# A change to a kernel

A Trainium2 kernel in Tile for eight cores. Each change is traced through the code before it is run; then its result is given, and at the end why.

## The inputs

From the reference program:

~~~python
kernel_name = 'mk_prb_d2_jaxref_r8_1b3f9f'
~~~

The reference program's inputs, by name, type and shape, before any split over the cores:

~~~text
L0_attn_seq: bfloat16 [4, 256, 256]
L0_attn_w_norm: bfloat16 [256]
L0_attn_w_qkv: bfloat16 [256, 6144]
L0_attn_w_out: bfloat16 [2048, 256]
L0_attn_pm: bfloat16 [2, 32, 16, 64]
L0_ffn_weight: bfloat16 [256, 256]
L0_ffn_bias: bfloat16 [256]
L0_ffn_ln_gamma: bfloat16 [256]
L0_ffn_ln_beta: bfloat16 [256]
L1_attn_w_qkv: bfloat16 [2560, 256]
L1_attn_w_o: bfloat16 [256, 2048]
L1_ffn_w_fc: bfloat16 [1024, 256]
L1_ffn_w_proj: bfloat16 [256, 1024]
~~~

## The kernel

This version passes the check below.

~~~python
import contextlib
import numpy as np
import ml_dtypes
from concourse import mybir
import concourse.bass as bass
from concourse.libnrt import PhysicalAddress, get_dma_mask_from_physical, logical_to_physical_core_id
AF = mybir.ActivationFunctionType
ALU = mybir.AluOpType
AX = mybir.AxisListType
BF = mybir.dt.bfloat16
F32 = mybir.dt.float32
EPS32 = float(np.finfo(np.float32).eps)
def input_shard_spec():
    return {
        "L0_attn_seq": (("core_a", "core_b"), None, None),
        "L0_attn_w_out": (("core_a", "core_b", "hbm"), None),
        "L0_attn_pm": (None, ("core_a", "core_b", "hbm"), None, None),
        "L1_attn_w_o": (None, "hbm"),
    }
def _tables():
    i = np.arange(32, dtype=np.float64)
    inv = 1.0 / 10000.0 ** (2.0 * i / 64.0)
    ang = inv[:, None] * np.arange(256, dtype=np.float64)[None, :]
    c, s = np.cos(ang), np.sin(ang)
    J = np.zeros((128, 128))
    for m in range(128):
        J[m + 32 if m % 64 < 32 else m - 32, m] = 1.0 if m % 64 < 32 else -1.0
    t = np.concatenate([np.concatenate([c] * 4, 0), np.concatenate([-s, s, -s, s], 0), np.concatenate([s] * 4, 0), J], 1)
    return np.ascontiguousarray(t.astype(np.float32).astype(ml_dtypes.bfloat16))
def kernel(tc, ins, outs):
    nc = tc.nc
    with (
        tc.sbuf_pool(name="sb", bufs=1) as P,
        tc.sbuf_pool(name="wk", bufs=3) as W,
        tc.psum_pool(name="pbig", bufs=4) as PB,
        tc.psum_pool(name="pmm", bufs=3) as PM,
        tc.psum_pool(name="pfl", bufs=1) as PF,
    ):
        with tc.manual_schedule():
            _body(tc, nc, ins, outs[0], P, W, PB, PM, PF)
def _body(tc, nc, ins, out, P, W, PB, PM, PF):
    V, S, G, T = nc.vector, nc.scalar, nc.gpsimd, nc.tensor
    def bcast(ap, n):
        return ap.unsqueeze(2).to_broadcast([ap.shape[0], ap.shape[1], n])
    def fl(ap):
        n = len(ap.shape)
        return ap.rearrange("p a b -> p (a b)") if n == 3 else ap.rearrange("p a b c -> p (a b c)")
    def mm():
        return PM.tile([128, 512], F32, name="mmps", tag="mmps")
    def mmb():
        return PM.tile([128, 1024], BF, name="mmps", tag="mmps")
    def big():
        return PB.tile([128, 512], F32, name="big", tag="big")
    def bigb():
        return PB.tile([128, 1024], BF, name="big", tag="big")
    def fill(n, cols=512):
        for _ in range(n):
            T.matmul(fps[:, 0:cols], lhsT=ones[:, 0:128], rhs=ones[:, 0:cols], start=True, stop=True)
    ones = P.tile([128, 512], BF, name="ones")
    V.memset(ones[:, 0:128], 1.0)
    V.memset(ones[:, 128:512], 1.0)
    ident = P.tile([128, 128], BF, name="ident")
    G.affine_select(out=ident[:], in_=ones[:, 0:128], pattern=[[-1, 128]], compare_op=ALU.is_equal,
                    fill=0.0, base=0, channel_multiplier=1)
    nident = P.tile([128, 128], BF, name="nident")
    V.tensor_scalar(out=nident[:], in0=ident[:], scalar1=-1.0, scalar2=None, op0=ALU.mult)
    fps = PF.tile([128, 512], F32, name="fps")
    sme = P.tile([128, 8, 20], F32, name="sme")
    sm = P.tile([128, 20], F32, name="sm")
    every = P.tile([128, 2, 8, 256], BF, name="every")
    xs = P.tile([128, 2, 2, 256], BF, name="xs")
    tl = P.tile([128, 2, 256], BF, name="tl")
    tqT = P.tile([128, 2, 256], BF, name="tqT")
    vcol = P.tile([128, 6], F32, name="vcol")
    x = P.tile([128, 2, 256], BF, name="x")
    nc.sync.dma_start(out=x[:], in_=ins["L0_attn_seq"][0].rearrange("(n p) d -> p n d", p=128))
    pm = P.tile([4, 2, 128], BF, name="pm")
    nc.scalar.dma_start(out=pm[:], in_=ins["L0_attn_pm"].rearrange("k (c r) j e -> (k c) r (j e)", r=2)[:, :, 0:128])
    pid = nc.sync.partition_id()
    ph = pid % 2
    l0w = P.tile([128, 2, 256], BF, name="l0w")
    nc.scalar.dma_start(out=l0w[:], in_=ins["L0_ffn_weight"].rearrange("(n p) d -> p n d", p=128))
    wos = P.tile([128, 2, 256], BF, name="wos")
    nc.scalar.dma_start(out=wos[:], in_=ins["L0_attn_w_out"].rearrange("(n p) d -> p n d", p=128))
    wqs = P.tile([128, 2, 256], BF, name="wqs")
    nc.sync.dma_start(out=wqs[:], in_=ins["L0_attn_w_qkv"][:, bass.ds(pid * 256, 256)].rearrange("(n p) o -> p n o", p=128))
    fcs = P.tile([128, 2, 256], BF, name="fcs")
    nc.sync.dma_start(out=fcs[:, 0, :], in_=ins["L1_ffn_w_fc"][bass.ds(pid * 128, 128), :])
    nc.sync.dma_start(out=fcs[:, 1, :].rearrange("p (n c) -> p n c", n=2), in_=ins["L1_ffn_w_proj"][:, bass.ds(pid * 128, 128)].rearrange("(n p) c -> p n c", p=128))
    nc.scalar.preload_act_table_set("gelu_and_others")
    wqkv = ins["L1_attn_w_qkv"]
    wn = P.tile([128, 10, 256], BF, name="wn")
    nc.sync.dma_start(out=wn[:, 8:10, :], in_=wqkv[2048:2560, :].rearrange("(b h p) d -> h p b d", b=2, h=2)[bass.ds(ph, 1)].rearrange("h p b d -> (h p) b d"))
    nc.sync.dma_start(out=wn[:, 0:8, :], in_=wqkv[bass.ds(ph * 1024, 1024), :].rearrange("(n p) d -> p n d", p=128))
    vec = P.tile([6, 128], BF, name="vec")
    hm = P.tile([128, 4], F32, name="hm")
    V.memset(hm[:], -0.5)
    DK = P.tile([128, 2, 4], BF, name="DK")
    V.memset(DK[:], 0.0)
    DV = P.tile([128, 2, 5], BF, name="DV")
    V.memset(DV[:], 0.0)
    onesf = P.tile([128, 128], F32, name="onesf")
    V.memset(onesf[:], 1.0)
    PT = P.tile([41, 256], BF, name="PT")
    V.memset(PT[:], -1.0)
    V.memset(PT[32:41, :], 1.0)
    VA = P.tile([128, 2, 2, 65], BF, name="VA")
    V.memset(VA[:, :, :, 64:65], 1.0)
    hv = nc.vector.partition_id() % 2
    fill(6)
    l0T = mmb()
    for c in range(2):
        for n in range(2):
            T.transpose(l0T[:, c * 256 + n * 128:c * 256 + n * 128 + 128], l0w[:, n, c * 128:(c + 1) * 128], ident[:])
    wtg = P.tile([128, 2, 8, 256], BF, name="wtg")
    stack = contextlib.ExitStack()
    cc = stack.enter_context(tc.collective(replica_groups=[list(range(8))], shared_outs=[sme[:], wtg[:]], sems=3))
    recv = cc.sems
    Bm = P.tile([41, 256], BF, name="Bm")
    vecs = ["L0_attn_w_norm", "L0_ffn_ln_gamma", "L0_ffn_ln_beta"]
    def vload(j):
        G.dma_start(out=vec[2 * j:2 * j + 2, :], in_=ins[vecs[j]].rearrange("(n p) -> n p", p=128))
    for j in range(3):
        vload(j)
    st = P.tile([128, 2, 6], F32, name="st")
    mv = P.tile([128, 2, 2], F32, name="mv")
    for n in range(2):
        V.bn_stats(out=st[:, n, :], in_=x[:, n, :])
    for n in range(2):
        V.bn_aggr(out=mv[:, n, :], in_=st[:, n, :])
    dkv = P.tile([4, 2, 2, 64], BF, name="dkv")
    V.tensor_tensor(out=dkv[:, 0], in0=pm[:, :, 64:128], in1=pm[:, :, 0:64], op=ALU.subtract)
    V.tensor_tensor(out=dkv[:, 1], in0=pm[:, :, 64:128], in1=pm[:, :, 0:64], op=ALU.add)
    rr = P.tile([128, 2, 2], F32, name="rr")
    rw = P.tile([128, 2, 2], F32, name="rw")
    V.tensor_scalar(out=rw[:, 0, :], in0=mv[:, :, 1], scalar1=1.0 + EPS32, scalar2=EPS32 * 1e-5, op0=ALU.mult, op1=ALU.add)
    V.tensor_scalar(out=rw[:, 1, :], in0=mv[:, :, 1], scalar1=1.0 + 1e-5, scalar2=1e-10, op0=ALU.mult, op1=ALU.add)
    G.tensor_tensor(out=rr[:], in0=rw[:], in1=hm[:].rearrange("p (a b) -> p a b", a=2), op=ALU.pow)
    G.dma_start(out=Bm[40:41, :], in_=ins["L0_ffn_bias"].rearrange("(o d) -> o d", o=1))
    dps = bigb()
    for j in range(2):
        T.transpose(dps[:, j * 4:j * 4 + 4], dkv[:, j].rearrange("p a b -> p (a b)"), ident[0:4, 0:4])
    DKf, DVf = fl(DK[:]), fl(DV[:])
    V.tensor_copy(out=DKf[0:64, 0:8:6], in_=dps[0:64, 0:2])
    V.tensor_copy(out=DKf[64:128, 1:8:6], in_=dps[64:128, 0:2])
    V.tensor_copy(out=DVf[0:64, 0:10:7], in_=dps[0:64, 2:4])
    V.tensor_copy(out=DVf[64:128, 1:10:7], in_=dps[64:128, 2:4])
    V.tensor_copy(out=DVf[:, 4:10:5], in_=dps[:, 6:8])
    wqp = bigb()
    for c in range(2):
        for n in range(2):
            T.transpose(wqp[:, c * 256 + n * 128:c * 256 + n * 128 + 128], wqs[:, n, c * 128:(c + 1) * 128], ident[:])
    wqT = P.tile([128, 2, 256], BF, name="wqT")
    V.tensor_copy(out=fl(wqT[:]), in_=wqp[:, 0:512])
    junk = P.tile([128, 512], BF, name="junk")
    lacc = P.tile([128, 1], F32, name="lacc")
    S.activation(out=junk[:], in_=fl(l0w[:]), func=AF.Abs, accum_out=lacc[:])
    for j in range(2):
        S.activation(out=junk[:, 0:256], in_=fcs[:, j, :], func=AF.Abs, accum_out=sm[:, 18 + j:19 + j])
    lps = big()
    T.matmul(lps[:, 0:1], lhsT=onesf[:], rhs=lacc[:], start=True, stop=True)
    vps = bigb()
    T.transpose(vps[:, 0:6], vec[:], ident[0:6, 0:6])
    abp = big()
    for k in range(2):
        for c in range(2):
            T.matmul(abp[:, k * 4:k * 4 + 4], lhsT=wqT[:, c, k * 128:(k + 1) * 128], rhs=DK[:, c, :], start=(c == 0), stop=(c == 1))
    for k in range(2):
        for c in range(2):
            T.matmul(abp[:, 8 + k * 5:13 + k * 5], lhsT=wos[:, c, k * 128:(k + 1) * 128], rhs=DV[:, c, :], start=(c == 0), stop=(c == 1))
    nmr = P.tile([128, 2], F32, name="nmr")
    V.scalar_tensor_tensor(out=nmr[:], in0=mv[:, :, 0], scalar=-1.0, in1=rr[:, 1, :], op0=ALU.mult, op1=ALU.mult)
    V.tensor_scalar(out=xs[:, 0, 0, :], in0=x[:, 0, :], scalar1=mv[:, 0, 0:1], scalar2=rr[:, 0, 0:1], op0=ALU.subtract, op1=ALU.mult)
    lm = P.tile([128, 2], F32, name="lm")
    V.tensor_scalar(out=lm[:, 0:1], in0=lps[:, 0:1], scalar1=0.5 / 65536.0, scalar2=0.5e-5, op0=ALU.mult, op1=ALU.add)
    V.tensor_scalar(out=lm[:, 1:2], in0=lps[:, 0:1], scalar1=-0.5 / 65536.0, scalar2=-0.5e-5, op0=ALU.mult, op1=ALU.add)
    V.tensor_copy(out=vcol[:], in_=vps[:, 0:6])
    V.tensor_copy(out=sm[:, 0:18], in_=abp[:, 0:18])
    V.tensor_scalar(out=xs[:, 0, 1, :], in0=x[:, 1, :], scalar1=mv[:, 1, 0:1], scalar2=rr[:, 0, 1:2], op0=ALU.subtract, op1=ALU.mult)
    cc.remote_dma_broadcast_einops(sme[:], sm[:], remote_sem=recv[0], repeat="R p f -> S p R f")
    cc.wait_inc(recv[0], 16, acquire=[sme[:]])
    tab = P.tile([128, 896], BF, name="tab")
    G.dma_start(out=tab[:], in_=nc.inline_tensor(_tables(), name="ropetab")[:])
    woT = P.tile([128, 8, 256], BF, name="woT")
    for n in range(2):
        S.activation(out=xs[:, 1, n, :], in_=x[:, n, :], func=AF.Identity, scale=rr[:, 1, n:n + 1], bias=nmr[:, n:n + 1])
    tp = mmb()
    for n in range(2):
        for c in range(2):
            T.transpose(tp[:, c * 256 + n * 128:c * 256 + n * 128 + 128], xs[:, 0, n, c * 128:(c + 1) * 128], ident[:])
    tp2 = mmb()
    for n in range(2):
        for c in range(2):
            T.transpose(tp2[:, c * 256 + n * 128:c * 256 + n * 128 + 128], xs[:, 1, n, c * 128:(c + 1) * 128], ident[:])
    xrT = P.tile([128, 2, 128], BF, name="xrT")
    xfT = P.tile([128, 2, 256], BF, name="xfT")
    S.copy(out=xrT[:], in_=tp[:, 0:512].rearrange("p (c t two) -> p c t two", c=2, two=2)[:, :, :, 1])
    V.tensor_scalar(out=fl(tl[:]), in0=l0T[:, 0:512], scalar1=lm[:, 1:2], scalar2=None, op0=ALU.is_lt)
    V.scalar_tensor_tensor(out=fl(tqT[:]), in0=l0T[:, 0:512], scalar=lm[:, 0:1], in1=fl(tl[:]), op0=ALU.is_gt, op1=ALU.subtract)
    for c in range(2):
        S.activation(out=xfT[:, c, :], in_=tp2[:, c * 256:(c + 1) * 256], func=AF.Identity, scale=vcol[:, 2 + c:3 + c], bias=vcol[:, 4 + c:5 + c])
    wT = P.tile([128, 2, 1280], BF, name="wT")
    w2 = bigb()
    for k in range(2):
        for b in range(2):
            T.transpose(w2[:, k * 256 + b * 128:k * 256 + b * 128 + 128], wn[:, 8 + b, k * 128:(k + 1) * 128], ident[:])
    def w0trans(k):
        tile = bigb()
        for b in range(8):
            T.transpose(tile[:, b * 128:(b + 1) * 128], wn[:, b, k * 128:(k + 1) * 128], ident[:])
        return tile
    w0 = [w0trans(0)]
    AB = P.tile([128, 4, 40], BF, name="AB")
    sB = sme[:, :, 8:18].rearrange("p r (k h) -> p k r h", k=2)
    for k in range(2):
        V.tensor_scalar(out=AB[:, k, 0:32].rearrange("p (r h) -> p r h", h=4), in0=sme[:, :, k * 4:k * 4 + 4], scalar1=vcol[:, k:k + 1],
                        scalar2=None, op0=ALU.mult)
    V.tensor_scalar(out=AB[:, 2:4, 0:32].rearrange("p k (r h) -> p k r h", h=4), in0=sB[:, :, :, 0:4], scalar1=0.5, scalar2=None, op0=ALU.mult)
    V.tensor_scalar(out=AB[:, 2:4, 32:40], in0=sB[:, :, :, 4], scalar1=0.5, scalar2=None, op0=ALU.mult)
    dd = big()
    for k in range(2):
        T.matmul(dd[0:32, 0:128], lhsT=AB[:, k, 0:32], rhs=xrT[:, k, :], start=(k == 0), stop=(k == 1))
    S.activation(out=PT[0:32, 1:256:2], in_=dd[0:32, 0:128], func=AF.Tanh, scale=0.0625)
    S.copy(out=wT[:, :, 1024:1280], in_=w2[:, 0:512].rearrange("p (k c) -> p k c", k=2))
    gps = abp[:, 32:48]
    T.matmul(gps.rearrange("p (r s) -> p r s", s=2), lhsT=onesf[:], rhs=sme[:, :, 18:20], start=True, stop=True)
    xps = [mm(), mm()]
    for n in range(2):
        T.matmul(xps[n][:, 0:256], lhsT=ident[:], rhs=x[:, n, :], start=True, stop=False)
    S.copy(out=wT[:, 0, 0:1024], in_=w0[0][:])
    btp = mmb()
    for k in range(2):
        T.transpose(btp[0:40, k * 128:(k + 1) * 128], AB[:, 2 + k, :], ident[:])
    for k in range(2):
        for n in range(2):
            T.matmul(xps[n][:, 0:256], lhsT=xfT[:, k, n * 128:(n + 1) * 128], rhs=tqT[:, k, :], start=False, stop=False)
    gs = P.tile([128, 2], F32, name="gs")
    gam = P.tile([128, 5, 2], F32, name="gam")
    U = 1.0 + EPS32
    TOT = 262144.0
    V.tensor_reduce(out=gs[:], in_=gps.rearrange("p (r s) -> p s r", s=2), axis=AX.X, op=ALU.add)
    V.tensor_scalar(out=gam[:, 1, :], in0=gs[:], scalar1=0.5 / TOT, scalar2=0.5e-6, op0=ALU.mult, op1=ALU.add)
    V.tensor_scalar(out=gam[:, 2, :], in0=gs[:], scalar1=-0.5 / TOT, scalar2=-0.5e-6, op0=ALU.mult, op1=ALU.add)
    V.tensor_scalar(out=gam[:, 3, :], in0=gs[:], scalar1=0.5 * U / TOT, scalar2=0.5e-6 * U, op0=ALU.mult, op1=ALU.add)
    V.tensor_scalar(out=gam[:, 4, :], in0=gs[:], scalar1=-0.5 * U / TOT, scalar2=-0.5e-6 * U, op0=ALU.mult, op1=ALU.add)
    V.tensor_copy(out=Bm[0:40, :], in_=btp[0:40, 0:256])
    for n in range(2):
        T.matmul(xps[n][:, 0:256], lhsT=PT[:, n * 128:(n + 1) * 128], rhs=Bm[:], start=False, stop=True)
    sg = P.tile([128, 2, 2, 256], BF, name="sg")
    sgp = [big(), big()]
    wts = P.tile([128, 2, 256], BF, name="wts")
    def tern(j):
        for i in range(2):
            if j:
                S.activation(out=sg[:, i, j, :], in_=fcs[:, j, :], func=AF.Sign, bias=gam[:, 3 + i, j:j + 1])
            else:
                V.tensor_scalar(out=sg[:, i, j, :], in0=fcs[:, j, :], scalar1=gam[:, 1 + i, j:j + 1], scalar2=None, op0=ALU.is_lt if i else ALU.is_gt)
    def tern_t(j):
        for b in range(2):
            for i in range(2):
                T.matmul(sgp[j][:, b * 128:b * 128 + 128], lhsT=sg[:, i, j, b * 128:(b + 1) * 128], rhs=(nident if i and j == 0 else ident)[:],
                         start=(i == 0), stop=(i == 1))
    x1 = P.tile([128, 2, 256], F32, name="x1")
    wK = P.tile([128, 2, 2, 2, 128], BF, name="wK")
    for k in range(2):
        kw = wT[:, k, 1024:1152].rearrange("p (v e) -> p v e", v=2)
        G.tensor_copy(out=wK[:, k, :, 0, :].rearrange("p v (u e) -> p v u e", u=2),
                      in_=kw.unsqueeze(2).to_broadcast([128, 2, 2, 64]))
        for h in range(2):
            G.tensor_copy(out=wK[:, k, :, 1, :].rearrange("p v (u e) -> p v u e", u=2)[:, :, :, h * 32:h * 32 + 32],
                          in_=kw[:, :, 32 - h * 32:64 - h * 32].unsqueeze(2).to_broadcast([128, 2, 2, 32]))
    st1 = P.tile([128, 2, 6], F32, name="st1")
    mv1 = P.tile([128, 2, 2], F32, name="mv1")
    rv = P.tile([128, 2, 2], F32, name="rv")
    r = P.tile([128, 2, 2], F32, name="r")
    xn = P.tile([128, 2, 256], BF, name="xn")
    xnT = P.tile([128, 2, 256], BF, name="xnT")
    def stats(n):
        V.bn_stats(out=st1[:, n, :], in_=xps[n][:, 0:256])
    def aggr(n):
        V.bn_aggr(out=mv1[:, n, :], in_=st1[:, n, :])
        V.tensor_scalar(out=rv[:, 0, n:n + 1], in0=mv1[:, n, 1:2], scalar1=1e-5, scalar2=None, op0=ALU.add)
        G.tensor_tensor(out=r[:, 0, n:n + 1], in0=rv[:, 0, n:n + 1], in1=hm[:, 0:1], op=ALU.pow)
    def norm(n):
        V.tensor_scalar(out=xn[:, n, :], in0=x1[:, n, :], scalar1=mv1[:, n, 0:1], scalar2=r[:, 0, n:n + 1],
                        op0=ALU.subtract, op1=ALU.mult)
    def normT(n):
        xnp = mmb()
        for c in range(2):
            T.transpose(xnp[:, c * 128:c * 128 + 128], xn[:, n, c * 128:(c + 1) * 128], ident[:])
        V.tensor_copy(out=xnT[:, :, n * 128:(n + 1) * 128], in_=xnp[:, 0:256].rearrange("p (c t) -> p c t", c=2))
    kp = P.tile([128, 2, 2, 256], BF, name="kp")
    qp = P.tile([128, 2, 8, 256], BF, name="qp")
    kabs = [P.tile([128, 2, 2, 128], BF, name=f"kab{t}") for t in range(2)]
    krs = [P.tile([128, 2, 2, 128], BF, name=f"kr{t}") for t in range(2)]
    qes = [P.tile([128, 8, 128], BF, name=f"qe{t}") for t in range(2)]
    def pe_k(t):
        tk = slice(t * 128, (t + 1) * 128)
        ps = mm() if t else big()
        for ab in range(2):
            for v in range(2):
                o = ps[:, ab * 256 + v * 128:ab * 256 + v * 128 + 128]
                for k in range(2):
                    T.matmul(o, lhsT=wK[:, k, v, ab, :], rhs=xnT[:, k, tk], start=(k == 0), stop=(k == 1))
        if t:
            return ps[:].rearrange("p (a v t) -> p a v t", a=2, v=2)
        S.copy(out=kabs[t][:].rearrange("p a b c -> p (a b c)"), in_=ps[:])
        return kabs[t][:]
    def dve_k(t, kab, mid=None):
        tk = slice(t * 128, (t + 1) * 128)
        tv = tab[:, 0:512].rearrange("p (a t) -> p a t", a=2)[:, :, tk]
        V.tensor_tensor(out=krs[t][:], in0=kab, in1=tv.unsqueeze(2).to_broadcast([128, 2, 2, 128]), op=ALU.mult)
        if mid:
            mid()
        V.tensor_tensor(out=kp[:, 0, :, tk], in0=krs[t][:, 0], in1=krs[t][:, 1], op=ALU.add)
    def pe_j(t, on_act=True):
        tk = slice(t * 128, (t + 1) * 128)
        ps = mm()
        T.matmul(ps[:, 0:256].rearrange("p (v t) -> p v t", v=2), lhsT=tab[:, 768:896], rhs=kp[:, 0, :, tk], start=True, stop=True)
        (S.copy if on_act else V.tensor_copy)(out=kp[:, 1, :, tk], in_=ps[:, 0:256].rearrange("p (v t) -> p v t", v=2))
    def pe_v(t, on_act):
        tk = slice(t * 128, (t + 1) * 128)
        ps = mm()
        for k in range(2):
            T.matmul(ps[:, 0:128], lhsT=xnT[:, k, tk], rhs=wT[:, k, 1152:1280], start=(k == 0), stop=(k == 1))
        (S.copy if on_act else V.tensor_copy)(out=VA[:, t, :, 0:64], in_=ps[:, 0:128].rearrange("p (v e) -> p v e", v=2))
    q1late = []
    def q1ev():
        q1late.pop()()
    def pe_q(t, h):
        tk = slice(t * 128, (t + 1) * 128)
        ps = mm() if t > h else big()
        for c in range(4 * h, 4 * h + 4):
            for k in range(2):
                T.matmul(ps[:, (c % 4) * 128:(c % 4) * 128 + 128], lhsT=wT[:, k, c * 128:(c + 1) * 128], rhs=xnT[:, k, tk],
                         start=(k == 0), stop=(k == 1))
        if (t, h) == (1, 0):
            return ps[:].rearrange("p (c t) -> p c t", c=4)
        def ev():
            S.copy(out=qes[t][:, 4 * h:4 * h + 4, :].rearrange("p a b -> p (a b)"), in_=ps[:])
        if t:
            q1late.append(ev)
        else:
            ev()
        return qes[t][:, 4 * h:4 * h + 4, :]
    def dve_q(t, h, q):
        tk = slice(t * 128, (t + 1) * 128)
        for j in range(2):
            tv = tab[:, j * 512 + t * 128:j * 512 + t * 128 + 128].unsqueeze(1).to_broadcast([128, 4, 128])
            (G if t and h else V).tensor_tensor(out=qp[:, j, 4 * h:4 * h + 4, tk], in0=q, in1=tv, op=ALU.mult)
    QC = float((128.0 - 1e-6) / 128.0)
    def clipmax(i, name):
        g = P.tile([128, 3], F32, name=name)
        V.tensor_reduce(out=g[:, 0:1], in_=i, axis=AX.X, op=ALU.max, apply_absolute_value=True)
        return g
    def clip(o, i, g):
        V.tensor_scalar(out=g[:, 1:2], in0=g[:, 0:1], scalar1=QC, scalar2=None, op0=ALU.mult)
        V.tensor_scalar(out=g[:, 2:3], in0=g[:, 0:1], scalar1=-QC, scalar2=None, op0=ALU.mult)
        V.tensor_scalar(out=o, in0=i, scalar1=g[:, 1:2], scalar2=g[:, 2:3], op0=ALU.min, op1=ALU.max)
    xo = P.tile([128, 256], BF, name="xo")
    xc = P.tile([128, 256], BF, name="xc")
    fsc = P.tile([128, 1], F32, name="fsc")
    tern(0)
    tern_t(0)
    S.copy(out=wts[:, 0, :], in_=sgp[0][:, 0:256])
    w0.append(w0trans(1))
    fill(1)
    stats(0)
    aggr(0)
    S.copy(out=x1[:, 0, :], in_=xps[0][:, 0:256])
    stats(1)
    cc.remote_dma_broadcast_einops(wtg[:, 0], wts[:, 0], remote_sem=recv[1], repeat="R p f -> S p R f")
    aggr(1)
    S.copy(out=x1[:, 1, :], in_=xps[1][:, 0:256])
    S.copy(out=wT[:, 1, 0:1024], in_=w0[1][:])
    tern(1)
    norm(0)
    V.tensor_scalar(out=xo[:], in0=x1[:, bass.ds(hv, 1), :].rearrange("p a b -> p (a b)"),
                    scalar1=mv1[:, bass.ds(hv, 1), 0:1].rearrange("p a b -> p (a b)"),
                    scalar2=None, op0=ALU.subtract)
    V.tensor_scalar(out=rv[:, 1, :], in0=mv1[:, :, 1], scalar1=1.0 + 1e-6, scalar2=1e-11, op0=ALU.mult, op1=ALU.add)
    G.tensor_tensor(out=r[:, 1, :], in0=rv[:, 1, :], in1=hm[:, 0:2], op=ALU.pow)
    G.memset(every[:], 0.0)
    gx = clipmax(xo[:], "gx")
    normT(0)
    clip(xc[:], xo[:], gx)
    k0 = pe_k(0)
    tern_t(1)
    tpo = mmb()
    for c in range(2):
        T.transpose(tpo[:, c * 128:(c + 1) * 128], xc[:, c * 128:(c + 1) * 128], ident[:])
    norm(1)
    S.activation(out=wts[:, 1, :], in_=sgp[1][:, 0:256], func=AF.Copy, scale=0.5)
    cc.remote_dma_broadcast_einops(wtg[:, 1], wts[:, 1], remote_sem=recv[2], repeat="R p f -> S p R f")
    q0a = pe_q(0, 0)
    xoT = P.tile([128, 2, 128], BF, name="xoT")
    V.tensor_copy(out=fl(xoT[:]), in_=tpo[:, 0:256])
    V.tensor_scalar(out=gam[:, 0, :], in0=gs[:], scalar1=1.0 / TOT, scalar2=None, op0=ALU.mult)
    V.scalar_tensor_tensor(out=fsc[:], in0=r[:, 1, bass.ds(hv, 1)], scalar=1.0, in1=gam[:, 0, 0:1], op0=ALU.mult, op1=ALU.mult)
    dve_k(0, k0)
    hg = P.tile([128, 1024], BF, name="hg")
    hst = P.tile([128, 2, 6], F32, name="hst")
    hmv = P.tile([128, 2], F32, name="hmv")
    hv2 = P.tile([128, 1], F32, name="hv2")
    hr = P.tile([128, 1], F32, name="hr")
    hps2 = [mm(), mm()]
    cc.wait_inc(recv[1], 16, acquire=[wtg[:, 0]])
    for j in range(2):
        for k in range(2):
            T.matmul(hps2[j][:].rearrange("p (r o) -> p r o", r=4), lhsT=xoT[:, k, :], rhs=wtg[:, 0, 4 * j:4 * j + 4, k * 128:(k + 1) * 128],
                     start=(k == 0), stop=(k == 1))
        S.activation(out=hg[:, j * 512:(j + 1) * 512], in_=hps2[j][:], func=AF.Gelu, scale=fsc[:])
    cc.wait_inc(recv[2], 16, acquire=[wtg[:, 1]])
    stack.close()
    nc.sync.dma_start_transpose(out=woT[:], in_=ins["L1_attn_w_o"][:, :])
    normT(1)
    q0b = pe_q(0, 1)
    dve_q(0, 0, q0a)
    for j in range(2):
        V.bn_stats(out=hst[:, j, :], in_=hg[:, j * 512:(j + 1) * 512])
    pe_j(0)
    q1b = pe_q(1, 1)
    q1ev()
    q1a = pe_q(1, 0)
    k1 = pe_k(1)
    nc.scalar.preload_act_table_set("exp_and_others")
    dve_q(0, 1, q0b)
    dve_q(1, 0, q1a)
    dve_k(1, k1, lambda: V.bn_aggr(out=hmv[:], in_=hst[:].rearrange("p a b -> p (a b)")))
    dve_q(1, 1, q1b)
    at = P.tile([128, 2, 16, 64], BF, name="at")
    atT = P.tile([128, 2, 8, 128], BF, name="atT")
    rcs = P.tile([128, 2, 16], F32, name="rcs")
    pk = {}
    def scores(kt, qt, kv):
        p = P.tile([128, 2, 4, 128], BF, name=f"pk{kt}{qt}{kv}")
        pk[kt, qt, kv] = p
        pss = [big(), big()]
        for j in range(2):
            for par in range(2):
                T.matmul(pss[par][:].rearrange("p (c q) -> p c q", c=4), lhsT=kp[64 * par:64 * par + 64, j, kv, kt * 128:kt * 128 + 128],
                         rhs=qp[64 * par:64 * par + 64, j, 4 * kv:4 * kv + 4, qt * 128:qt * 128 + 128],
                         start=(j == 0), stop=(j == 1))
        for par in range(2):
            S.activation(out=p[:, par].rearrange("p c q -> p (c q)"), in_=pss[par][:], func=AF.Exp, scale=0.125)
        if kt == qt:
            G.affine_select(out=p[:].rearrange("p a c q -> p (a c) q"), in_=p[:].rearrange("p a c q -> p (a c) q"),
                            pattern=[[0, 8], [1, 128]], compare_op=ALU.is_ge, fill=0.0, base=0, channel_multiplier=-1)
    def av(qt, kv, mid=None):
        avs = []
        for half in range(2):
            a = big() if qt else mm()
            avs.append(a[:, 0:260].rearrange("p (j e) -> p j e", j=4))
            for j in range(4):
                ch, par = 2 * half + j // 2, j % 2
                for kt in range(qt + 1):
                    T.matmul(avs[half][:, j, :], lhsT=pk[kt, qt, kv][:, par, ch, :], rhs=VA[:, kt, kv, :], start=(kt == 0), stop=(kt == qt))
            h0 = kv * 8 + half * 4
            V.reciprocal(out=rcs[:, qt, h0:h0 + 4], in_=avs[half][:, :, 64])
        for half in range(2):
            h0 = kv * 8 + half * 4
            V.tensor_tensor(out=at[:, qt, h0:h0 + 4, :], in0=avs[half][:, :, 0:64], in1=bcast(rcs[:, qt, h0:h0 + 4], 64), op=ALU.mult)
            if mid and half == 0:
                mid()
    def attr(qt, kv, on_act=True):
        tps = mmb()
        for c in range(4):
            h0 = kv * 8 + 2 * c
            T.transpose(tps[:, c * 128:(c + 1) * 128], at[:, qt, h0:h0 + 2, :].rearrange("p a b -> p (a b)"), ident[:])
        (S.copy if on_act else V.tensor_copy)(out=atT[:, qt, 4 * kv:4 * kv + 4, :].rearrange("p a b -> p (a b)"), in_=tps[:, 0:512])
    hx = P.tile([128, 1024], BF, name="hx")
    hc = P.tile([128, 1024], BF, name="hc")
    hT = P.tile([128, 8, 128], BF, name="hT")
    psc = P.tile([128, 1], F32, name="psc")
    def wo_mm(ops, qt, kv):
        for c in range(4 * kv, 4 * kv + 4):
            T.matmul(ops[:, 0:256], lhsT=atT[:, qt, c, :], rhs=woT[:, c, :], start=(c == 0), stop=(c == 7))
    def combine(ops, qt):
        V.scalar_tensor_tensor(out=every[:, qt, 0, :], in0=x1[:, qt, :], scalar=0.5, in1=ops[:, 0:256], op0=ALU.mult, op1=ALU.add)
    def arms(qt):
        for arm in tc.SwitchCoreId([mybir.EngineType.Pool], n=128):
            rank = arm.logical % 8
            src = logical_to_physical_core_id(arm.logical, 0)
            dst = logical_to_physical_core_id(arm.logical - rank, 0)
            pa = PhysicalAddress.from_phys(dst, node_id=0)
            if rank:
                cc.remote_dma(every[:, qt, rank, :], every[:, qt, 0, :], remote_sem=cc.sems[qt * (1 + rank // 4)], pid=pa.pnc,
                              routing_id=pa.rid, dma_engine_mask=get_dma_mask_from_physical(src, dst))
            else:
                inc = [bin(get_dma_mask_from_physical(logical_to_physical_core_id(arm.logical + k, 0), src)).count("1") for k in range(8)]
                if qt == 0:
                    cc.wait_entry_barrier(synchronizes=[every[:]])
                    cc.wait_inc(cc.sems[0], sum(inc[1:]), acquire=[every[:, 0]])
                else:
                    cc.wait_inc(cc.sems[1], sum(inc[1:4]), acquire=[every[:, 1, 0:4]])
                    cc.wait_inc(cc.sems[2], sum(inc[4:]), acquire=[every[:, 1, 4:8]])
    EN = [mybir.EngineType.Pool, mybir.EngineType.PE, mybir.EngineType.Activation, mybir.EngineType.DVE]
    rok = P.tile([128, 2, 2, 16], BF, name="rok")
    good = P.tile([1, 2], mybir.dt.int32, name="good")
    def guard_a(qt):
        G.tensor_scalar(out=rok[:, qt, 0], in0=rcs[:, qt], scalar1=1e-30, scalar2=None, op0=ALU.is_ge)
        G.tensor_scalar(out=rok[:, qt, 1], in0=rcs[:, qt], scalar1=1e25, scalar2=None, op0=ALU.is_le)
    def guard_b(qt):
        cps = mm()
        T.matmul(cps[0:1, 0:32], lhsT=ones[:, 0:1], rhs=rok[:, qt].rearrange("p a b -> p (a b)"), start=True, stop=True)
        with nc.allow_low_precision(reason='a count of at most 4096'):
            V.tensor_reduce(out=good[:, qt:qt + 1], in_=cps[0:1, 0:32], axis=AX.X, op=ALU.add)
    def guard_c(qt):
        ok = nc.values_load(good[0:1, qt:qt + 1], engines=EN, min_val=0, max_val=4096)
        with tc.If(ok != 4096):
            redo(qt)
    def redo(qt):
        nk = 128 * (qt + 1)
        for h in range(16):
            c, par = h // 2, h % 2
            kv = c // 4
            ps = big()
            for j in range(2):
                T.matmul(ps[:, 0:nk], lhsT=qp[64 * par:64 * par + 64, j, c, qt * 128:qt * 128 + 128],
                         rhs=kp[64 * par:64 * par + 64, j, kv, 0:nk], start=(j == 0), stop=(j == 1))
            sc = W.tile([128, 256], F32, name="sc")
            V.tensor_copy(out=sc[:, 0:nk], in_=ps[:, 0:nk])
            G.affine_select(out=sc[:, 0:nk], in_=sc[:, 0:nk], pattern=[[-1, nk]], compare_op=ALU.is_ge, fill=-3e38,
                            base=128 * qt, channel_multiplier=1)
            mx = W.tile([128, 3], F32, name="mx")
            V.tensor_reduce(out=mx[:, 0:1], in_=sc[:, 0:nk], axis=AX.X, op=ALU.max)
            V.tensor_scalar(out=sc[:, 0:nk], in0=sc[:, 0:nk], scalar1=mx[:, 0:1], scalar2=None, op0=ALU.subtract)
            pe = W.tile([128, 256], BF, name="pe")
            S.activation(out=pe[:, 0:nk], in_=sc[:, 0:nk], func=AF.Exp, scale=0.125, accum_out=mx[:, 1:2])
            V.reciprocal(out=mx[:, 2:3], in_=mx[:, 1:2])
            pn = W.tile([128, 256], BF, name="pn")
            V.tensor_scalar(out=pn[:, 0:nk], in0=pe[:, 0:nk], scalar1=mx[:, 2:3], scalar2=None, op0=ALU.mult)
            tps = mmb()
            for kt in range(qt + 1):
                T.transpose(tps[:, kt * 128:(kt + 1) * 128], pn[:, kt * 128:(kt + 1) * 128], ident[:])
            pT = W.tile([128, 256], BF, name="pT")
            V.tensor_copy(out=pT[:, 0:nk], in_=tps[:, 0:nk])
            ops = big()
            for kt in range(qt + 1):
                T.matmul(ops[:, 0:64], lhsT=pT[:, kt * 128:(kt + 1) * 128], rhs=VA[:, kt, kv, 0:64], start=(kt == 0), stop=(kt == qt))
            V.tensor_copy(out=at[:, qt, h, :], in_=ops[:, 0:64])
        for kv in range(2):
            attr(qt, kv)
        ops = big()
        for kv in range(2):
            wo_mm(ops, qt, kv)
        combine(ops, qt)
    scores(0, 0, 0)
    scores(0, 0, 1)
    pe_v(0, True)
    fill(2)
    scores(0, 1, 0)
    V.tensor_scalar(out=hx[:], in0=hg[:], scalar1=hmv[:, 0:1], scalar2=None, op0=ALU.subtract)
    V.tensor_scalar(out=hv2[:], in0=hmv[:, 1:2], scalar1=1e-6, scalar2=None, op0=ALU.add)
    G.tensor_tensor(out=hr[:], in0=hv2[:], in1=hm[:, 0:1], op=ALU.pow)
    cc = stack.enter_context(tc.collective(replica_groups=[list(range(8))], shared_outs=[every[:]], sems=3))
    pe_j(1, False)
    gh = clipmax(hx[:], "gh")
    clip(hc[:], hx[:], gh)
    av(0, 0)
    scores(1, 1, 0)
    pe_v(1, True)
    V.scalar_tensor_tensor(out=psc[:], in0=hr[:], scalar=2.0, in1=gam[:, 0, 1:2], op0=ALU.mult, op1=ALU.mult)
    scores(1, 1, 1)
    hps = mmb()
    for c in range(8):
        T.transpose(hps[:, c * 128:(c + 1) * 128], hc[:, c * 128:(c + 1) * 128], ident[:])
    V.tensor_copy(out=fl(hT[:]), in_=hps[:])
    av(0, 1)
    guard_a(0)
    scores(0, 1, 1)
    av(1, 0)
    attr(0, 0)
    attr(0, 1)
    pps = mm()
    for c in range(8):
        T.matmul(pps[:, 0:256], lhsT=hT[:, c, :], rhs=wtg[:, 1, c, :], start=(c == 0), stop=(c == 7))
    own = x1[:, bass.ds(hv, 1), :].rearrange("p a b -> p (a b)")
    V.scalar_tensor_tensor(out=own, in0=pps[:, 0:256], scalar=psc[:], in1=own, op0=ALU.mult, op1=ALU.add)
    guard_b(0)
    av(1, 1)
    guard_a(1)
    attr(1, 0)
    ops0 = mm()
    wo_mm(ops0, 0, 0)
    wo_mm(ops0, 0, 1)
    combine(ops0, 0)
    guard_c(0)
    arms(0)
    ops1 = big()
    wo_mm(ops1, 1, 0)
    for i in range(2):
        tps = mmb()
        for c in range(2):
            h0 = 8 + 4 * i + 2 * c
            T.transpose(tps[:, c * 128:(c + 1) * 128], at[:, 1, h0:h0 + 2, :].rearrange("p a b -> p (a b)"), ident[:])
        (V.tensor_copy if i else S.copy)(out=atT[:, 1, 4 + 2 * i:6 + 2 * i, :].rearrange("p a b -> p (a b)"), in_=tps[:, 0:256])
    guard_b(1)
    for c in range(4, 8):
        T.matmul(ops1[:, 0:256], lhsT=atT[:, 1, c, :], rhs=woT[:, c, :], start=False, stop=(c == 7))
    fin = P.tile([128, 2, 4, 256], BF, name="fin")
    ev = every[:].rearrange("p q (b h) f -> p q b h f", h=2)
    combine(ops1, 1)
    guard_c(1)
    V.tensor_tensor(out=fin[:, 0], in0=ev[:, 0, :, 0, :], in1=ev[:, 0, :, 1, :], op=ALU.add)
    nc.sync.dma_start(out=out[:, 0:128, :].rearrange("b p d -> p b d"), in_=fin[:, 0])
    arms(1)
    stack.close()
    for i in range(2):
        V.tensor_tensor(out=fin[:, 1, 2 * i:2 * i + 2, :], in0=ev[:, 1, 2 * i:2 * i + 2, 0, :], in1=ev[:, 1, 2 * i:2 * i + 2, 1, :], op=ALU.add)
        (nc.sync if i else nc.scalar).dma_start(out=out[2 * i:2 * i + 2, 128:256, :].rearrange("b p d -> p b d"), in_=fin[:, 1, 2 * i:2 * i + 2])
~~~

## The check

Each version is built for the chip and then run in the instruction-level simulator with its race detector on. The run must end, and the outputs must be finite and agree with the reference within bounds. A version can fail by a data race, a semaphore race, a deadlock, NaN or inf, wrong values, a read of memory that it has not written, or a refusal by the build. The simulator fills memory that was never written with NaN and refuses most reads of bytes that still belong to an earlier tile. Tile gives a tile its slot at its first write; tiles of one tag take their slots in the order in which the code first writes them, while other ready work may be reordered; a deadlock over slots is found when the kernel is built.

## Change 1, to the kernel above

~~~diff
--- before.py
+++ after.py
@@ -541,10 +541,11 @@
             V.tensor_copy(out=at[:, qt, h, :], in_=ops[:, 0:64])
         for kv in range(2):
             attr(qt, kv)
-        ops = big()
-        for kv in range(2):
-            wo_mm(ops, qt, kv)
-        combine(ops, qt)
+        if qt:
+            ops = big()
+            for kv in range(2):
+                wo_mm(ops, qt, kv)
+            combine(ops, qt)
     scores(0, 0, 0)
     scores(0, 0, 1)
     pe_v(0, True)
@@ -562,42 +563,41 @@
     pe_v(1, True)
     V.scalar_tensor_tensor(out=psc[:], in0=hr[:], scalar=2.0, in1=gam[:, 0, 1:2], op0=ALU.mult, op1=ALU.mult)
     scores(1, 1, 1)
+    scores(0, 1, 1)
     hps = mmb()
     for c in range(8):
         T.transpose(hps[:, c * 128:(c + 1) * 128], hc[:, c * 128:(c + 1) * 128], ident[:])
     V.tensor_copy(out=fl(hT[:]), in_=hps[:])
     av(0, 1)
     guard_a(0)
-    scores(0, 1, 1)
     av(1, 0)
     attr(0, 0)
     attr(0, 1)
+    guard_b(0)
     pps = mm()
     for c in range(8):
         T.matmul(pps[:, 0:256], lhsT=hT[:, c, :], rhs=wtg[:, 1, c, :], start=(c == 0), stop=(c == 7))
+    guard_c(0)
     own = x1[:, bass.ds(hv, 1), :].rearrange("p a b -> p (a b)")
     V.scalar_tensor_tensor(out=own, in0=pps[:, 0:256], scalar=psc[:], in1=own, op0=ALU.mult, op1=ALU.add)
-    guard_b(0)
     av(1, 1)
     guard_a(1)
     attr(1, 0)
     ops0 = mm()
     wo_mm(ops0, 0, 0)
-    wo_mm(ops0, 0, 1)
-    combine(ops0, 0)
-    guard_c(0)
-    arms(0)
-    ops1 = big()
-    wo_mm(ops1, 1, 0)
     for i in range(2):
         tps = mmb()
         for c in range(2):
             h0 = 8 + 4 * i + 2 * c
             T.transpose(tps[:, c * 128:(c + 1) * 128], at[:, 1, h0:h0 + 2, :].rearrange("p a b -> p (a b)"), ident[:])
         (V.tensor_copy if i else S.copy)(out=atT[:, 1, 4 + 2 * i:6 + 2 * i, :].rearrange("p a b -> p (a b)"), in_=tps[:, 0:256])
+    wo_mm(ops0, 0, 1)
+    combine(ops0, 0)
+    arms(0)
+    ops1 = big()
+    wo_mm(ops1, 1, 0)
     guard_b(1)
-    for c in range(4, 8):
-        T.matmul(ops1[:, 0:256], lhsT=atT[:, 1, c, :], rhs=woT[:, c, :], start=False, stop=(c == 7))
+    wo_mm(ops1, 1, 1)
     fin = P.tile([128, 2, 4, 256], BF, name="fin")
     ev = every[:].rearrange("p q (b h) f -> p q b h f", h=2)
     combine(ops1, 1)
~~~

### Trace

1. Hunks in order.
 - `redo`: the final `ops = big()`, `wo_mm`, `combine` now run only for qt=1.
 - `scores(0, 1, 1)` moves above `hps`, `av(0,1)` and `guard_a(0)` (tag big, `pk[0,1,1]`).
 - `guard_b(0)` moves ahead of `pps` (tag mmps, `good[0,0]`).
 - `guard_c(0)` moves between the `pps` matmuls and the `own` update, ahead of `av(1,1)`.
 - The two `tps` transposes for qt=1 chunks 4..7 move between the halves of `ops0`.
 - `combine(ops0,0)`, `arms(0)` and `wo_mm(ops1,1,0)` come after them.
 - The explicit c=4..7 loop becomes `wo_mm(ops1,1,1)`.

2. `scores(0,1,1)` reads `kp[..., 1, 0:128]` and `qp[..., 4:8, 128:256]`. The first is written by `dve_k(0)` and `pe_j(0)`, the second by `dve_q(1,1,q1b)`, all earlier in the text. Its two banks follow the two of `scores(1,1,1)`. With 4 big slots, each pair is released by its own Exp activations, which wait on nothing later. `av(0,1)` uses `mm()` because qt=0, and `av(1,0)` takes two big tiles afterwards. kt≠qt, so no mask is involved. `av(1,1)`, the only reader of `pk[0,1,1]`, is still later.

3. Are the guard's inputs ready at the new place? `rcs[:,0]` is filled by `av(0,0)` and `av(0,1)`, and `guard_a(0)` writes both halves of `rok[:,0]`. `guard_b(0)` then sums 128×32 = 4096 flags into `good[:,0:1]`, and `guard_c(0)` loads that. The order a, b, c is kept. The matmul for `cps` precedes the If on the PE, so no engine waits for a count computed after its own branch.

4. Does the skipped combine in `redo(0)` lose the repair? A taken branch rewrites `at[:,0,h,:]` for 16 heads, then `attr(0,0)` and `attr(0,1)` rewrite `atT[:,0]`. `wo_mm(ops0,0,0)`, `wo_mm(ops0,0,1)` and `combine(ops0,0)` now all follow the If, so they read the repaired `atT`. For qt=1, `guard_c(1)` still follows `combine(ops1,1)`, and there `redo` still combines. Both are consistent.

5. Suspicion: `pps` is live across the If, being written before and read by `own` after. How many mmps slots does the body need? `redo(0)` creates one `tps` per head, 16, plus two in `attr`: 18 tiles. `pps` holds one of three slots. Heads 0 and 1 can take the other two. Head 2 needs head 0's slot, freed by `V.tensor_copy(out=pT...)` inside the same body. The same holds for head 15 and for both `attr` tiles, freed by `S.copy`. Under allocation from a free pool, two slots suffice. A strict rotation would make the third tile wait for `pps`, whose reader is after the branch: a cycle. Slots here are allocated from those that are free, so the cycle does not form; this remains the most exposed point.

6. Big tiles across the If: `av(1,0)` has finished reading its pair in text before it, and `scores` pairs are consumed. The body uses `ps` and `ops` per head, all read inside it. Nothing big remains live.

7. `own` uses `hv`, computed on the vector engine near the top, long before the branch; it is valid on both paths. `own` still precedes both combines, so `x1` is complete. `redo(0)` no longer reads `x1`, so it cannot use the incomplete one.

8. `ops0`: c=0..3 with start at c=0, then four transposes into two other mmps tiles, then c=4..7 with stop at 7. Three tiles fill three slots exactly. Each has its own bank, so the Trainium skill's rule that a starting write clears accumulate bits over its own bank does not touch the open group. The `tps` readers, S and V copies, wait on nothing from `ops0`. `attr(1,0)`'s tile is released by its own S copy.

9. `ops1`: `wo_mm(ops1,1,0)` starts at c=0; `guard_b(1)` uses a mmps bank in between; `wo_mm(ops1,1,1)` gives start False for 4..7 and stop at 7, identical to the old loop. `atT[:,1,4:8]` is written earlier by the two copies.

10. `arms(0)` follows `combine(ops0,0)`, which writes `every[:,0,0]`. Its semaphores, counts and barrier are untouched, and `arms(1)` stays after it and after `guard_c(1)`. Both collectives keep their order.

11. Weighing: data flow, accumulate groups and semaphores close. The riskiest new access is `pps` held across the branch; it is closed by the `pT` copy releasing each `tps` within the body, leaving two slots to alternate. The forecast is a pass, with a slot deadlock as the main alternative.

Verdict before the run: it passes the check (chance of passing: 73 in 100).

### Result

The version deadlocked.

~~~text
concourse.bass_interp.DeadlockException: Deadlock detected!
Tile mmps_701 (needed by I-684, BassTileConditionalBlock from kernel.py::510) is waiting for a slot of tag 'mmps' (without tag= or offset=, a tile's tag is its name) of pool 'pmm' (bufs=3); only 1 of that tag's slots is held (by mmps_662), but this control-flow block can't start until as many are free as its body uses.
If the tiles on a line above must be live at the same time, raise bufs= for their tag or give some of them another tag.
Core 0, ins I-1065, InstTensorScalarPtr from kernel.py::582 deadlocked waiting for instruction I-684, BassTileConditionalBlock from kernel.py::510 to start in instruction I-1065
Core 0, ins I-1067, InstMatmult from kernel.py::457 deadlocked waiting for instruction I-684, BassTileConditionalBlock from kernel.py::510 to start in instruction I-1067
Core 0, ins I-1067, InstMatmult from kernel.py::457 deadlocked waiting for instruction I-1051, InstMatmult from kernel.py::540 to start in instruction I-1067
Core 0, ins I-1068, InstMatmult from kernel.py::457 deadlocked waiting for instruction I-1051, InstMatmult from kernel.py::540 to start in instruction I-1068
Core 0, ins I-1068, InstMatmult from kernel.py::457 deadlocked waiting for instruction I-1067, InstMatmult from kernel.py::457 to start in instruction I-1068
Core 0, ins I-1069, InstMatmult from kernel.py::457 deadlocked waiting for instruction I-1068, InstMatmult from kernel.py::457 to start in instruction I-1069
Core 0, ins I-1070, InstMatmult from kernel.py::457 deadlocked waiting for instruction I-1068, I
~~~

## Trying a fix

The message says that `mmps_701`, needed by the conditional block I-684, waits although only `mmps_662` holds one of three mmps slots. Two free slots are too few, so the block needs all three: its 18 `tps` tiles reuse them, but all must be free at its start. Step 5 named `pps` as live there and wrongly let two slots suffice. The change put `guard_c(0)` between the `pps` matmuls and the `own` update. The `own` update, I-1065, is the last reader of `pps` (so likely `mmps_662`) and waits for I-684: a cycle. The listing is cut at its end. A repair can finish that read before the branch. Moving `guard_c(0)` just below `own` does this and keeps it ahead of `av(1,1)`. At `guard_c(1)` no such tile is live.

~~~diff
--- before.py
+++ after.py
@@ -578,7 +578,7 @@
     for c in range(8):
         T.matmul(pps[:, 0:256], lhsT=hT[:, c, :], rhs=wtg[:, 1, c, :], start=(c == 0), stop=(c == 7))
-    guard_c(0)
     own = x1[:, bass.ds(hv, 1), :].rearrange("p a b -> p (a b)")
     V.scalar_tensor_tensor(out=own, in0=pps[:, 0:256], scalar=psc[:], in1=own, op0=ALU.mult, op1=ALU.add)
+    guard_c(0)
     av(1, 1)
     guard_a(1)
~~~

With `own` traced first, `pps`, `cps`, `hps` and the `attr` tiles all have their last readers before the branch, so three mmps slots come free; the big tiles of `av(1,0)` and the scores are read too. `redo(0)` reads no `x1`, so the update cannot disturb it. The remaining risk is a fault hidden in the later order: `ops0` with two `tps` tiles fills exactly three slots, but no branch lies inside that group. A pass is expected. Chance of passing: 90 in 100.

The patched version passed the check.

The run confirms that the block can be ordered once `own` has read `pps`; the patched version was not run on a chip. The patch cures the fault. It gives up only the branch's place ahead of the `own` update. Moving `pps = mm()` and its matmuls below `guard_c(0)` is another place to mend, untried. No run tested the shortened `redo(0)` alone.

## Why change 1 failed

The deciding rule comes from the message: a control-flow block "can't start until as many are free as its body uses". Reuse lets the body's 18 `tps` tiles share three slots, but it does not let the block start while only two are free. In the passing kernel `guard_c(0)` stood after `combine(ops0, 0)`, when `cps`, `pps` and `ops0` had all been read, so the block found every `mmps` slot free.

On a chip. The build stops while the instructions are being ordered, so no program exists and nothing reaches a chip.

The trace in hindsight. Step 5 went wrong. It found the right tile and the right 18 requests, and saw a cycle under strict rotation, then closed with "Slots here are allocated from those that are free, so the cycle does not form". That applied tile-by-tile reuse to a conditional block, assuming the block could start with two slots and recycle them inside. No line was quoted for it.

Tile schedules an `If` as one discrete unit, and the body's slots must be free before it starts. The code showed what to count: `tc.If` in `guard_c`, `tps = mmb()` and `attr` in `redo`, `bufs=3` on `pmm`, and the reader of `pps` printed after `guard_c(0)`.

Step 11 repeats the error by closing the riskiest access on the `pT` copy. Step 6's count of `big` holds, since no such tile is live across the branch. Step 8's three tiles are counted rightly, and the patched version passes with them in that order.

To carry over. When a change moves a Tile `If` between a tile's write and its last read, in PSUM or in SBUF, count the slots of that tag the body uses as needed all at once before the block starts, add every tile of the tag that stays live across it and that the body does not use, and compare the sum with `bufs`; the body may reuse its slots once it runs, as 18 tiles did with three slots in the passing kernel, but that reuse does not let the block start with fewer of them free.
